# A change to a kernel

A Trainium2 kernel in raw Bass. Each change is traced through the code before it is run; then its result is given, and at the end why.

## The inputs

From the reference program:

~~~python
kernel_name = 'mk_prb_d1_jaxref_r8_34d001'
_drawn_inputs = setup_inputs
def setup_inputs(seed: int=0):
    np.random.seed(seed)
    _w = jnp.asarray
    def _L0_attn_setup():
        import jax, jax.numpy as jnp
        import numpy as np
        B, T, D = (1, 256, 512)
        H, G = (32, 8)
        HD = D // H
        REP = H // G
        KV_DIM = 2 * HD * G
        key = jax.random.key(seed)
        k0, k1, k2, k3 = jax.random.split(key, 4)
        x = jax.random.normal(k0, (B, T, D), dtype=jnp.float32)
        Wq = jax.random.normal(k1, (D, D), dtype=jnp.float32) * 0.02
        Wkv = jax.random.normal(k2, (D, KV_DIM), dtype=jnp.float32) * 0.02
        Wo = jax.random.normal(k3, (D, D), dtype=jnp.float32) * 0.02
        bo = jnp.zeros((D,), dtype=jnp.float32)
        return {'x': x, 'Wq': Wq, 'Wkv': Wkv, 'Wo': Wo, 'bo': bo}
    _L0_attn_in = _L0_attn_setup()
    def _L0_ffn_setup():
        import jax, jax.numpy as jnp
        import numpy as np
        H = 512
        I = 256
        E = 16
        TOPK = 4
        SI = 256
        key = jax.random.key(seed)
        ks = jax.random.split(key, 9)
        s = 0.02
        return {'hidden_states': jax.random.normal(ks[0], (2, 256, H), dtype=jnp.float32), 'gate_w': jax.random.normal(ks[1], (E, H), dtype=jnp.float32) * s, 'bias': jnp.zeros((E,), dtype=jnp.float32), 'Wg': jax.random.normal(ks[2], (E, I, H), dtype=jnp.float32) * s, 'Wu': jax.random.normal(ks[3], (E, I, H), dtype=jnp.float32) * s, 'Wd': jax.random.normal(ks[4], (E, H, I), dtype=jnp.float32) * s, 'Sg': jax.random.normal(ks[5], (SI, H), dtype=jnp.float32) * s, 'Su': jax.random.normal(ks[6], (SI, H), dtype=jnp.float32) * s, 'Sd': jax.random.normal(ks[7], (H, SI), dtype=jnp.float32) * s}
    _L0_ffn_in = _L0_ffn_setup()
    _d = {'L0_attn_x': _L0_attn_in['x'], 'L0_attn_Wq': _L0_attn_in['Wq'], 'L0_attn_Wkv': _L0_attn_in['Wkv'], 'L0_attn_Wo': _L0_attn_in['Wo'], 'L0_attn_bo': _L0_attn_in['bo'], 'L0_ffn_gate_w': _L0_ffn_in['gate_w'], 'L0_ffn_bias': _L0_ffn_in['bias'], 'L0_ffn_Wg': _L0_ffn_in['Wg'], 'L0_ffn_Wu': _L0_ffn_in['Wu'], 'L0_ffn_Wd': _L0_ffn_in['Wd'], 'L0_ffn_Sg': _L0_ffn_in['Sg'], 'L0_ffn_Su': _L0_ffn_in['Su'], 'L0_ffn_Sd': _L0_ffn_in['Sd']}
    _x0 = _d['L0_attn_x']
    _d['L0_attn_x'] = jax.random.normal(jax.random.fold_in(jax.random.key(seed), 1), (4, 256, 512), dtype=_x0.dtype)
    del _x0
    return _d
def setup_inputs(seed=0):
    import zlib
    import numpy as np
    out = dict(_drawn_inputs(seed))
    spreads = {'L0_attn_bo': (0.0, 0.1), 'L0_ffn_bias': (0.0, 0.53)}
    factors = {'L0_attn_Wq': 8.0,
     'L0_ffn_gate_w': 4.329,
     'L0_ffn_Wg': 3.313,
     'L0_ffn_Wu': 3.262,
     'L0_ffn_Wd': 3.241}
    for name, (base, spread) in spreads.items():
        noise = np.random.default_rng([zlib.crc32(name.encode()), seed]).standard_normal(out[name].shape)
        drawn = base * np.exp(spread * noise) if base else spread * noise
        out[name] = jnp.asarray(drawn.astype(out[name].dtype))
    for name, factor in factors.items():
        out[name] = (out[name] * factor).astype(out[name].dtype)
    return out
~~~

## The kernel

This version passes the check below. Parts that the changes do not touch are left out, as marked.

~~~python
from contextlib import ExitStack
import concourse.bass as bass
from concourse import mybir
F32 = mybir.dt.float32
F32R = mybir.dt.float32r
BF16 = mybir.dt.bfloat16
F16 = mybir.dt.float16
I32 = mybir.dt.int32
ALU = mybir.AluOpType
ACT = mybir.ActivationFunctionType
AX = mybir.AxisListType
P = 128
B, T, D = 4, 256, 512
NTOK = B * T
NT = NTOK // P
KD = D // P
H, G = 32, 8
HD = D // H
REP = H // G
QT = T // P
NE, TOPK, FI = 16, 4, 256
FK = FI // P
NSLOT = (TOPK * NTOK + (NE - TOPK) + NE * (P - 1)) // P
BESIDE = ((0, 1), (2,), (3,), (4, 5), (6,), (7, 8), (9,), (10, 11))
SPS = sum(len(s) for s in BESIDE)
assert B * SPS == NSLOT + 1 and SPS % 2 == 0
NCOL = 1 + NSLOT
WCOLS = KD * 2 * FI + FK * D
GUC = KD * 2 * FI
PARTS = (slice(0, GUC), slice(GUC, WCOLS))
HALVES = (slice(0, GUC // 2), slice(GUC // 2, GUC))
STEPS = HALVES + PARTS[1:]
VG = G * HD + NE
QROWS = 3 * HD
VCOL = 3 * HD + 1
QF = H * HD // P
SCALE = HD ** -0.5
BIG = 1.0e30
EPS = 1e-5
class Steps:
    def __init__(self, eng, sem):
        self.eng, self.sem, self.n = eng, sem, 0
    def did(self, instruction):
        instruction.then_inc(self.sem, 1)
        self.n += 1
    def wait(self):
        self.eng.wait_ge(self.sem, self.n)
def block_program(nc, x, wqk, wvg, wo, bo, ebias, wexp, out):
    table = nc.dram_tensor("slot_table", [P, NCOL * 2], F32, kind="Internal").ap()
    xn_rows = nc.dram_tensor("xn_rows", [NTOK + P, D], F32, kind="Internal").ap()
    q_parts = nc.dram_tensor("q_parts", [QF * P, 2, T], F32, kind="Internal").ap()
    k_parts = nc.dram_tensor("k_parts", [P, 2, NTOK], F32, kind="Internal").ap()
    ctx = ExitStack()
    with ctx:
        def sb(name, shape, dt):
            return ctx.enter_context(nc.sbuf_tensor(name, shape, dt))
        def sem(name):
            return ctx.enter_context(nc.semaphore(name))
# ... lines 59 to 86 left out
        zT = sb("zT", [P, 2, 2, FK, P], F32R)
        ysb = sb("ysb", [P, 2, D], F32)
        xflat = xn[:, :, :].rearrange("p t d -> p (t d)")
        pexp = xflat[:, 0:3072].rearrange("p (b n) -> p b n", b=2)
# ... lines 91 to 100 left out
        ctxs = sb("ctxs", [P, QT, D], F32)
        base = ctxs
        ctxT = stage[:, 0, :, :].rearrange("p f t -> p (f t)").bitcast(F32).rearrange("p (a k n) -> p a k n", a=QT, k=KD)
        stats = sb("stats", [P, NT, 6], F32)
# ... lines 105 to 111 left out
        mask16 = sb("mask16", [P, NT, NE], BF16)
        ecount = sb("ecount", [P, 6, NE], F32)
        sgt = sb("sgt", [P, NE, NT - 1], F32)
        scmp = xflat[:, 3072:3072 + NCOL * NE].rearrange("p (s e) -> p s e", e=NE)
        sexp = sb("sexp", [P, 2, NCOL], F32)
        sexp_i = sb("sexp_i", [P, 3, NCOL], I32)
        where = sb("where", [P, 3, NCOL], I32)
        dest_f = sb("dest_f", [P, NT, TOPK], F32)
        dest_i = sb("dest_i", [P, NT, TOPK], I32)
        tpos_i = sb("tpos_i", [P, 4, NT, TOPK], I32)
        pair = sb("pair", [P, NT, TOPK, 2], F32)
        psum = ctx.enter_context(nc.psum_tensor("psum", [P, 8, 512], F32))
        def bank(i, cols=512):
            return psum[:, i, 0:cols]
        def sems(names):
            return [sem(n) for n in names.split()]
        (const_ready, sqrt_in, sqrt_done, dve_step, pool_step, xn_ready, xnT_ps, xnT_sb, xn_stored, vg_ps, vg_done,
         rexp_done, mask_ready, ranks_ps, slots_known, pair_ready, table_zero, scattered, table_back,
         v_ready) = sems(
            "const_ready sqrt_in sqrt_done dve_step pool_step xn_ready xnT_ps xnT_sb xn_stored vg_ps vg_done "
            "rexp_done mask_ready ranks_ps slots_known pair_ready table_zero scattered table_back v_ready")
        (xt_ps, xt_high, xt_sb, gu_ps, th_done, z_done, zt_ps, zt_high, zt_sb, dn_ps, y_sb, shared_done,
         xs_high, xs_low, ws_high, ws_low, *w_ready_high_low) = sems(
            "xt_ps xt_high xt_sb gu_ps th_done z_done zt_ps zt_high zt_sb dn_ps y_sb shared_done "
            "xs_high xs_low ws_high ws_low gu_ready down_ready gu_high down_high gu_low down_low")
        w_ready, w_high, w_low = (w_ready_high_low[i:i + 2] for i in (0, 2, 4))
        (proj_ps, hi_done, lo_done, ones_set, max_ps, negm_done, nmT_ps, nmT_sb, nm_in, st_ps, exp_done, masked,
         hi16_done, lo16_done, pv_ps, csum_done, ctx_done, ct_ps, ct_sb, wo_ps, att_sb, att_out, k_out, stored) = sems(
            "proj_ps hi_done lo_done ones_set max_ps negm_done nmT_ps nmT_sb nm_in st_ps exp_done masked "
            "hi16_done lo16_done pv_ps csum_done ctx_done ct_ps ct_sb wo_ps att_sb att_out k_out stored")
        wvg_in, wqk_in, wo_in, small_in = sems("wvg_in wqk_in wo_in small_in")
        x_in = [sem(f"x_in{i}") for i in range(4)]
        we_in = [[sem(f"{part}_in{i}") for i in range(2)] for part in ("gu", "down")]
        base_in = [sem(f"base_in{i}") for i in range(2)]
        xg_in = [sem(f"xg_in{i}") for i in range(2)]
        y_out = [sem(f"y_out{i}") for i in range(2)]
        parts_out = [sem(f"parts_out{i}") for i in range(QF)]
        packed = [sem(f"packed{i}") for i in range(2)]
        def arrivals(e):
            return e // 2 + 1 + e % 2
        HALF_PACK = 6 * 16
        U1 = NT + 1
        GU, XT, DN, PV = 5, 6, 7, 4
        WO = (PV, 3)
        block = ctx.enter_context(nc.Block())
        def pack_half(eng, half, b):
            for row, (kpart, qpart) in enumerate(((0, 0), (1, 0), (0, 1))):
                base = 64 * half + HD * row
                eng.dma_start(k_pack[base:base + HD, :, :].rearrange("r c t -> r (c t)").bitcast(F32),
                              k_parts[2 * HD * b + half * HD:2 * HD * b + (half + 1) * HD, kpart, :]).then_inc(packed[half], 16)
                eng.dma_start(q_pack[base:base + HD, :, :].bitcast(F32),
                              q_parts[half * T:(half + 1) * T, qpart, :].rearrange("(h r) t -> r h t", r=HD)
                              ).then_inc(packed[half], 16)
        @block.sync
        def _(sp):
            for i in range(4):
                sp.dma_start(xn[:, 2 * i:2 * i + 2, :],
                             x[2 * i * P:(2 * i + 2) * P, :].rearrange("(t p) d -> p t d", p=P)).then_inc(x_in[i], 16)
            sp.dma_start(wvg_sb[:, :, :], wvg).then_inc(wvg_in, 16)
            sp.dma_start(ebias_sb[:, :], ebias.rearrange("(a n) -> a n", a=1).broadcast_to([P, NE])).then_inc(small_in, 16)
            sp.dma_start(bo_sb[:, :], bo.rearrange("(a n) -> a n", a=1).broadcast_to([P, D])).then_inc(small_in, 16)
            sp.dma_start(wqk_sb[:, :, :], wqk).then_inc(wqk_in, 16)
            def load_base(t):
                sp.dma_start(base[:, t % 2, :], x[t * P:(t + 1) * P, :]).then_inc(base_in[t % 2], 16)
            for part, cols in enumerate(PARTS):
                sp.dma_start(wraw[:, 1, cols], wexp[NE, :, cols]).then_inc(we_in[part][1], 16)
            for t in range(NT):
                sp.wait_ge(xn_ready, t + 1)
                sp.dma_start(xn_rows[t * P:(t + 1) * P, :], xn[:, t, :]).then_inc(xn_stored, 16)
            load_base(0)
            load_base(1)
            for c in range(B):
                sp.wait_ge(lo_done, c + 1)
                sp.dma_start(k_parts[:, :, c * T:(c + 1) * T], stage[:, :, c, :].bitcast(F32)).then_inc(k_out, 16)
            for f in range(QF):
                sp.wait_ge(lo_done, B + f + 1)
                sp.dma_start(q_parts[f * P:(f + 1) * P], stage[:, :, f, :].bitcast(F32)).then_inc(parts_out[f], 16)
            for part, cols in enumerate(PARTS):
                sp.dma_start(wraw[:, 0, cols], wexp[0, :, cols]).then_inc(we_in[part][0], 16)
            sp.wait_ge(k_out, 16 * B)
            sp.wait_ge(ones_set, 1)
            for half in range(2):
                for f in (2 * half, 2 * half + 1):
                    sp.wait_ge(parts_out[f], 16)
                pack_half(sp, half, 0)
            sp.dma_start(wo_sb[:, :, :], wo).then_inc(wo_in, 16)
            for part in range(2):
                sp.wait_ge(we_in[part][0], 16)
                sp.sem_inc(w_ready[part], 1)
            sp.wait_ge(ws_low, len(STEPS))
            for part, cols in enumerate(PARTS):
                sp.dma_start(wraw[:, 1, cols], wexp[1, :, cols]).then_inc(we_in[part][1], 16)
            for t in range(NT):
                sp.wait_ge(shared_done, t + 1)
                sp.dma_start(out[t * P:(t + 1) * P, :], base[:, t % 2, :]).then_inc(stored, 16)
                if t + 2 < NT:
                    sp.wait_ge(stored, 16 * (t + 1))
                    load_base(t + 2)
                if t == NT - 3:
                    sp.wait_ge(scattered, 16 * NT * TOPK)
                    sp.dma_start(tab[:, :, :].rearrange("p s c -> p (s c)"), table).then_inc(table_back, 16)
            def announce(part, e):
                sp.wait_ge(we_in[part][e % 2], 16 * arrivals(e))
                sp.sem_inc(w_ready[part], 1)
            def load(part, e):
                sp.wait_ge(w_low[part], (2 - part) * (e - 1))
                sp.dma_start(wraw[:, e % 2, PARTS[part]], wexp[e, :, PARTS[part]]).then_inc(we_in[part][e % 2], 16)
            announce(0, 1)
            for e in range(2, NE):
                load(0, e)
                if e > 2:
                    announce(1, e - 2)
                announce(0, e)
                if e > 2:
                    load(1, e - 1)
            announce(1, NE - 2)
            load(1, NE - 1)
            announce(1, NE - 1)
        @block.gpsimd
        def _(pool):
            own = Steps(pool, pool_step)
            pool.sem_inc(exp_done, 1)
            own.did(nc.gpsimd.memset(ident[:, :], 0.0))
            own.wait()
            own.did(nc.gpsimd.affine_select(out=ident[:, :], in_=ident[:, :], compare_op=ALU.not_equal, fill=1.0, base=0,
                                            pattern=[[-1, P]], channel_multiplier=1))
            own.wait()
            pool.sem_inc(const_ready, 1)
            own.did(nc.gpsimd.memset(ident_b[:, :], 0.0))
            own.did(nc.gpsimd.memset(mask_b[:, :], 0.0))
            own.did(nc.gpsimd.memset(before_b[:, :], 1.0))
            own.did(nc.gpsimd.memset(tab[:, :, 1], 0.0))
            own.did(nc.gpsimd.iota(tab[:, :, 0].bitcast(I32), pattern=[[0, NCOL]], base=NTOK, channel_multiplier=1))
            own.did(nc.gpsimd.memset(ones_b[:, :], 1.0))
            own.did(nc.gpsimd.memset(ones_f[:, :], 1.0))
            own.wait()
            own.did(nc.gpsimd.affine_select(out=ident_b[:, :], in_=ident_b[:, :], compare_op=ALU.not_equal, fill=1.0,
                                            base=0, pattern=[[-1, P]], channel_multiplier=1))
            own.did(nc.gpsimd.affine_select(out=mask_b[:, :], in_=mask_b[:, :], compare_op=ALU.is_ge, fill=-BIG, base=0,
                                            pattern=[[-1, P]], channel_multiplier=1))
            own.did(nc.gpsimd.affine_select(out=before_b[:, :], in_=before_b[:, :], compare_op=ALU.is_gt, fill=0.0, base=0,
                                            pattern=[[1, P]], channel_multiplier=-1))
            for m, step, base in ((kcount, 1, 1), (tile4, TOPK, 0), (lim, P, P), (siota, 1, -1)):
                own.did(nc.gpsimd.iota(m[:, :], pattern=[[step, m.shape[1]]], base=base, channel_multiplier=0,
                                       allow_small_or_imprecise_dtypes=True))
            for k in range(TOPK):
                own.did(nc.gpsimd.iota(pair[:, :, k, 0].bitcast(I32), pattern=[[P, NT]], base=0, channel_multiplier=1))
            own.wait()
            pool.sem_inc(const_ready, 1)
            pool.dma_start(table, tab[:, :, :].rearrange("p s c -> p (s c)")).then_inc(table_zero, 16)
            pool.wait_ge(small_in, 32)
            half_rows = NTOK + P // 2
            pool.dma_start(out[NTOK:half_rows, :], bo_sb[0:P // 2, :]).then_inc(y_out[0], 16)
            pool.dma_start(out[half_rows:NTOK + P, :], bo_sb[P // 2:P, :]).then_inc(y_out[1], 16)
            pool.dma_start(xn_rows[NTOK:NTOK + P, :], bo_sb[:, :]).then_inc(att_out, 16)
            pool.wait_ge(table_zero, 16)
            pool.wait_ge(pair_ready, 1)
            for j in range(NT):
                for k in range(TOPK):
                    nc.gpsimd.indirect_dma_start(
                        out=table.rearrange("p (s c) -> (p s) c", c=2),
                        out_offset=bass.IndirectOffsetOnAxis(ap=tpos_i[:, 3, j, k:k + 1], axis=0),
                        in_=pair[:, j, k, :], in_offset=None).then_inc(scattered, 16)
            pool.wait_ge(table_back, 16)
            pool.wait_ge(xn_stored, 16 * NT)
            def rows_of(s):
                return bass.IndirectOffsetOnAxis(ap=tab[:, s + 1, 0:1].bitcast(I32), axis=0)
            def gather(s, par, free):
                if free is not None:
                    pool.wait_ge(xt_ps, free)
                nc.gpsimd.indirect_dma_start(out=xg[:, par, :], out_offset=None, in_=xn_rows,
                                             in_offset=rows_of(s)).then_inc(xg_in[par], 16)
            def causal(b, g):
                pool.wait_ge(exp_done, G * b + g + 2)
                first = pexp[:, g % 2, 0:1024].rearrange("p (r q) -> p r q", r=REP)[:, :, 0:P]
                second = pexp[:, g % 2, 1024:1536].rearrange("p (r q) -> p r q", r=REP)
                for block_ in (first, second):
                    nc.gpsimd.affine_select(out=block_, in_=block_, compare_op=ALU.is_ge, fill=0.0, base=0,
                                            pattern=[[0, REP], [1, P]], channel_multiplier=-1).then_inc(masked, 1)
            def add_rows(b, j):
                s, par = SPS * b + (j - 1), 1 - j % 2
                pool.wait_ge(y_sb, s + 3)
                pool.wait_ge(y_out[1 - par], 8 * SPS * b + 16 * ((j + 1) // 2 + 1))
                if j == 0:
                    pool.wait_ge(att_out, 16 * b + 16)
                nc.gpsimd.indirect_dma_start(out=out, out_offset=rows_of(s), in_=ysb[:, par, :], in_offset=None,
                                             compute_op=ALU.add).then_inc(y_out[par], 16)
            def down_low(place, number):
                pool.wait_ge(w_high[1], number)
                nc.gpsimd.tensor_tensor(wsplit[:, place, 1, PARTS[1]], wraw[:, place, PARTS[1]],
                                        wsplit[:, place, 0, PARTS[1]].bitcast(F32), ALU.subtract).then_inc(w_low[1], 1)
            def down_low_of(s):
                number = pool.value_load(where[0:1, 2, s + 1:s + 2], min_val=0, max_val=NE)
                with pool.If(number > 0):
                    place = pool.value_load(where[0:1, 0, s + 1:s + 2], min_val=0, max_val=1)
                    down_low(bass.ds(place, 1), number)
                pool.end_ifs()
            def add_attention(b):
                pool.wait_ge(att_sb, QT * b + (QT + 1))
                pool.wait_ge(y_out[0], 8 * SPS * b + (8 * SPS + 16))
                pool.dma_start(out[T * b:T * (b + 1), :].rearrange("(t p) d -> p t d", p=P), att[:, :, :],
                               accum_op=ALU.add).then_inc(att_out, 16)
            def sequence(b, last):
                for g in range(G):
                    causal(b, g)
                    for j in BESIDE[g]:
                        if not (last and j + 3 >= SPS - 1):
                            gather(SPS * b + (j + 3), 1 - j % 2, SPS * b + (j + 2))
                        if not (last and j == SPS - 1):
                            down_low_of(SPS * b + j)
                        add_rows(b, j)
                add_attention(b)
            gather(0, 0, None)
            gather(1, 1, None)
            gather(2, 0, 1)
            down_low(0, 1)
            pool.wait_ge(att_out, 16)
            pool.wait_ge(stored, 16 * NT)
            for b in range(B):
                sequence(b, b == B - 1)
            pool.wait_ge(att_out, 16 * B + 16)
        @block.scalar
        def _(act):
            S = nc.scalar.activation
            act.sem_inc(y_sb, 1)
            act.sem_inc(w_high[0], 1)
            act.wait_ge(sqrt_in, 1)
            S(sm[:, 1, :], sm[:, 0, :], ACT.Sqrt).then_inc(sqrt_done, 1)
            for t in range(NT):
                act.wait_ge(xnT_ps, t + 1)
                S(xT[:, :, t * P:(t + 1) * P], bank(t % 2).rearrange("p (k n) -> p k n", k=KD),
                  ACT.Copy).then_inc(xnT_sb, 1)
            for t in range(NT):
                act.wait_ge(vg_ps, t + 1)
                S(vg_sb[:, t, :], bank(2 + t % 2, VG), ACT.Copy).then_inc(vg_done, 1)
            act.wait_ge(vg_done, NT)
            act.wait_ge(xn_stored, 16 * NT)
            S(rt[:, 0, :, :], vg_sb[:, :, G * HD:VG], ACT.Exp, scale=-1.0).then_inc(rexp_done, 1)
            def high_part(n, f, src):
                act.wait_ge(proj_ps, n + 1)
                S(stage[:, 0, f, :], src, ACT.Copy).then_inc(hi_done, 1)
            for n in range(B + QF):
                if n == B:
                    act.wait_ge(we_in[0][1], 16)
                    act.wait_ge(we_in[1][1], 16)
                    for cols in STEPS:
                        S(wsplit[:, 0, 0, cols], wraw[:, 1, cols], ACT.Copy).then_inc(ws_high, 1)
                    act.wait_ge(k_out, 16 * B)
                high_part(n, n % QF, bank(n % 4, T))
            def tanh(n, par):
                act.wait_ge(gu_ps, n + 1 - (n >= U1) if isinstance(n, int) else n)
                if not isinstance(n, int) or n >= 2:
                    act.wait_ge(z_done, n - 1)
                S(th[:, par, :], bank(GU, FI), ACT.Tanh, scale=0.5).then_inc(th_done, 1)
            def z_high(n, par, source=DN):
                act.wait_ge(zt_ps, n + 1)
                S(zT[:, par, 0, :, :], bank(source, FI).rearrange("p (k n) -> p k n", k=FK),
                  ACT.Copy).then_inc(zt_high, 1)
            def x_high(s, par):
                act.wait_ge(xt_ps, s + 1)
                S(xgT[:, par, 0, :, :], bank(XT).rearrange("p (k n) -> p k n", k=KD), ACT.Copy).then_inc(xt_high, 1)
            def weights_high(place, number, cols, part):
                act.wait_ge(w_ready[part], number)
                S(wsplit[:, place, 0, cols], wraw[:, place, cols], ACT.Copy).then_inc(w_high[part], 1)
# ... lines 376 to 390 left out
            def down_high(s):
                number = act.value_load(where[0:1, 2, s + 1:s + 2], min_val=0, max_val=NE)
                with act.If(number > 0):
                    place = act.value_load(where[0:1, 0, s + 1:s + 2], min_val=0, max_val=1)
                    weights_high(bass.ds(place, 1), number, PARTS[1], 1)
                act.end_ifs()
            def y_evac(b, j):
                s, par = SPS * b + (j - 1), 1 - j % 2
                act.wait_ge(dn_ps, s + (U1 + 1))
                act.wait_ge(y_out[par], 8 * SPS * b + 16 * (j // 2 + 1))
                S(ysb[:, par, :], bank(DN), ACT.Copy, scale=tab[:, s + 1, 1:2]).then_inc(y_sb, 1)
            def xs_high_part(n):
                S(xgT[:, n % 2, 0, :, :], xT[:, :, n * P:(n + 1) * P], ACT.Copy).then_inc(xs_high, 1)
            xs_high_part(0)
            xs_high_part(1)
            for n in range(NT):
                if n:
                    z_high(n - 1, (n - 1) % 2, XT)
                tanh(n, n % 2)
                if n + 2 < NT:
                    xs_high_part(n + 2)
            z_high(NT - 1, 1, XT)
            def minus_maxima(idx, half):
                act.wait_ge(nmT_ps, idx + 1)
                S(negmT[:, :], psum[0:QT * H // 2, 3, 0:P], ACT.Copy).then_inc(nmT_sb, 1)
                act.wait_ge(nmT_sb, idx + 1)
                for qt in range(QT):
                    act.dma_start(q_pack[64 * half + QROWS:64 * half + QROWS + 1, :, qt * P:(qt + 1) * P].bitcast(F32),
                                  negmT[qt * H // 2:(qt + 1) * H // 2, :].bitcast(F32)).then_inc(nm_in, 16)
            minus_maxima(0, 0)
            for i, cols in enumerate(STEPS):
                if i == 2:
                    act.wait_ge(dn_ps, NT)
                weights_high(0, 1, cols, i // 2)
            x_high(0, 0)
            act.wait_ge(slots_known, 1)
            act.wait_ge(v_ready, 1)
            act.wait_ge(table_back, 16)
            def numerators(b, g):
                act.wait_ge(st_ps, G * b + g + 1)
                act.wait_ge(lo16_done, G * b + g + 1)
                S(pexp[:, g % 2, :], psum[:, 0:3, :].rearrange("p a n -> p (a n)"), ACT.Exp,
                  scale=SCALE).then_inc(exp_done, 1)
            def high16(b, g):
                act.wait_ge(masked, 2 * (G * b + g + 1))
                act.wait_ge(pv_ps, G * b + g + 1)
                S(phi[:, g % 2, :], pexp[:, g % 2, :], ACT.Copy).then_inc(hi16_done, 1)
            def context_evac(b):
                for qt in range(QT):
                    act.wait_ge(ct_ps, QT * b + qt + 1)
                    S(ctxT[:, qt, :, :], bank(qt).rearrange("p (k n) -> p k n", k=KD), ACT.Copy).then_inc(ct_sb, 1)
            def sequence(b, last):
                for g in range(G):
                    if g == 4 and not last:
                        for f in (0, 1):
                            act.wait_ge(parts_out[f], 16 * b + 32)
                        pack_half(act, 0, b + 1)
                    numerators(b, g)
                    if g < QF and not last:
                        high_part(QF * b + (B + QF + g), g, bank(3, T))
                    for j in BESIDE[g]:
                        s = SPS * b + j
                        slot_parts(s, 1 - j % 2, not (last and j + 1 >= SPS - 1))
                        if j == BESIDE[g][-1] and (g == 3 or g == 7 and not last):
                            minus_maxima(2 * b + (g // 4 + 1), 1 - g // 4)
                        if not (last and j == SPS - 1):
                            tanh(s + U1, j % 2)
                        if j == BESIDE[g][0]:
                            high16(b, g)
                        if j == BESIDE[g][0] and g < QF and not last:
                            act.wait_ge(lo_done, QF * b + (B + QF + g + 1))
                            act.dma_start(q_parts[g * P:(g + 1) * P], stage[:, :, g, :].bitcast(F32)).then_inc(parts_out[g], 16)
                        if not (last and j == SPS - 1):
                            down_high(s)
                        y_evac(b, j)
                if not last:
                    for f in range(QF):
                        act.wait_ge(parts_out[f], 16 * b + 32)
                context_evac(b)
                if not last:
                    pack_half(act, 1, b + 1)
# ... lines 472 to 474 left out
        def _(dve):
            own = Steps(dve, dve_step)
            V = nc.vector
            def op(ins):
                own.did(ins)
                own.wait()
            dve.sem_inc(lo16_done, 2)
            dve.sem_inc(csum_done, 1)
            dve.sem_inc(att_sb, 1)
            own.did(V.memset(k_pack[32:64, :, :].bitcast(F32), 1.0))
            own.did(V.memset(k_pack[96:128, :, :].bitcast(F32), 1.0))
# ... lines 486 to 492 left out
            own.wait()
            V.tensor_scalar(sm[:, 0, :], mv[:, :, 1], EPS, None, ALU.add).then_inc(sqrt_in, 1)
            dve.wait_ge(sqrt_done, 1)
            op(V.reciprocal(sm[:, 2, :], sm[:, 1, :]))
            op(V.tensor_tensor(sm[:, 3, :], sm[:, 2, :], sm[:, 2, :], ALU.mult))
            op(V.tensor_tensor(sm[:, 4, :], sm[:, 3, :], sm[:, 0, :], ALU.mult))
            op(V.tensor_scalar(sm[:, 5, :], sm[:, 4, :], -0.5, 1.5, ALU.mult, ALU.add))
            op(V.tensor_tensor(sm[:, 6, :], sm[:, 5, :], sm[:, 2, :], ALU.mult))
            for t in range(NT):
                V.tensor_scalar(xn[:, t, :], xn[:, t, :], mv[:, t, 0:1], sm[:, 6, t:t + 1], ALU.subtract,
                                ALU.mult).then_inc(xn_ready, 1)
            def over_experts(a):
                return a.rearrange("p (t a) -> p t a", a=1).broadcast_to([P, NT, NE])
# ... lines 506 to 516 left out
            def low_part(n, f, src):
                dve.wait_ge(hi_done, n + 1)
                V.tensor_tensor(stage[:, 1, f, :], src, stage[:, 0, f, :].bitcast(F32), ALU.subtract).then_inc(lo_done, 1)
# ... lines 520 to 545 left out
            def per_choice(a):
                return a.rearrange("p t (a e) -> p t a e", a=1).broadcast_to([P, NT, TOPK, NE])
# ... lines 548 to 551 left out
            op(V.tensor_tensor(oh[:, 2], oh[:, 1], per_choice(rt[:, 13, :, :]), ALU.mult))
            op(V.tensor_reduce(pair[:, :, :, 1], oh[:, 2], AX.X, ALU.add))
            def ws_low_part(i):
                dve.wait_ge(ws_high, i + 1)
                V.tensor_tensor(wsplit[:, 0, 1, STEPS[i]], wraw[:, 1, STEPS[i]], wsplit[:, 0, 0, STEPS[i]].bitcast(F32),
                                ALU.subtract).then_inc(ws_low, 1)
# ... lines 558 to 563 left out
            def xs_low_part(n):
                dve.wait_ge(xs_high, n + 1)
                V.tensor_tensor(xgT[:, n % 2, 1, :, :], xT[:, :, n * P:(n + 1) * P],
                                xgT[:, n % 2, 0, :, :].bitcast(F32), ALU.subtract).then_inc(xs_low, 1)
# ... lines 568 to 575 left out
            op(V.tensor_tensor(sgt[:, :, :], ecount[:, 0, :].rearrange("p (e a) -> p e a", a=1).broadcast_to(by_limit),
                               lim[:, :].rearrange("p (a m) -> p a m", a=1).broadcast_to(by_limit), ALU.is_gt))
            op(V.tensor_reduce(ecount[:, 1, :], sgt[:, :, :], AX.X, ALU.add))
            op(V.tensor_scalar(ecount[:, 2, :], ecount[:, 1, :], 1.0, None, ALU.add))
            op(V.tensor_tensor_scan(ecount[:, 3, :], ones_f[:, 0:NE], ecount[:, 2, :], 0.0, ALU.mult, ALU.add))
            op(V.tensor_tensor(ecount[:, 4, :], ecount[:, 3, :], ecount[:, 2, :], ALU.subtract))
            op(V.tensor_scalar(ecount[:, 5, :], ecount[:, 4, :], 1.0, float(P), ALU.add, ALU.mult))
            op(V.tensor_tensor(rt[:, 1, :, :], bank(PV, NT * NE).rearrange("p (t e) -> p t e", t=NT),
                               ecount[:, 5, :].rearrange("p (a e) -> p a e", a=1).broadcast_to([P, NT, NE]), ALU.add))
            op(V.tensor_tensor(oh[:, 3], oh[:, 1], per_choice(rt[:, 1, :, :]), ALU.mult))
            op(V.tensor_reduce(dest_f[:, :, :], oh[:, 3], AX.X, ALU.add))
            op(V.tensor_copy(dest_i[:, :, :], dest_f[:, :, :]))
            own.did(V.tensor_scalar(tpos_i[:, 0], dest_i[:, :, :], 7, None, ALU.arith_shift_right))
            op(V.tensor_scalar(tpos_i[:, 1], dest_i[:, :, :], P - 1, None, ALU.bitwise_and))
            op(V.tensor_scalar(tpos_i[:, 2], tpos_i[:, 1], float(NCOL), None, ALU.mult))
            V.tensor_tensor(tpos_i[:, 3], tpos_i[:, 2], tpos_i[:, 0], ALU.add).then_inc(pair_ready, 1)
            def slot_experts():
                by_slot = [P, NCOL, NE]
                op(V.tensor_tensor(scmp[:, :, :], siota[:, :].rearrange("p (s a) -> p s a", a=1).broadcast_to(by_slot),
                                   ecount[:, 3, :].rearrange("p (a e) -> p a e", a=1).broadcast_to(by_slot), ALU.is_ge))
                op(V.tensor_reduce(sexp[:, 0, :], scmp[:, :, :], AX.X, ALU.add))
                op(V.tensor_scalar(sexp[:, 1, :], sexp[:, 0, :], float(NE - 1), None, ALU.min))
                op(V.tensor_copy(sexp_i[:, 0, :], sexp[:, 1, :]))
                own.did(V.tensor_scalar(where[:, 0, :], sexp_i[:, 0, :], 1, None, ALU.bitwise_and))
                own.did(V.tensor_scalar(where[:, 1, :], sexp_i[:, 0, :], 1.0, None, ALU.add))
                own.did(V.memset(sexp_i[:, 1, 0:1], 0))
                op(V.tensor_tensor(sexp_i[:, 1, 1:NCOL], sexp_i[:, 0, 1:NCOL], sexp_i[:, 0, 0:NCOL - 1], ALU.subtract))
                V.tensor_tensor(where[:, 2, :], where[:, 1, :], sexp_i[:, 1, :], ALU.mult).then_inc(slots_known, 1)
            val = vg_sb[:, :, 0:G * HD].rearrange("p t (g d) -> p t g d", g=G)
            res = [vres[:, c].rearrange("p t (g d) -> p t g d", g=G) for c in range(2)]
            vp = [v_pack[:, :, :, c * HD:(c + 1) * HD] for c in range(3)]
            def split_value(c):
                if c < 2:
                    op(V.tensor_copy(vp[c], val if c == 0 else res[c - 1]))
                    op(V.tensor_tensor(res[c], val if c == 0 else res[c - 1], vp[c], ALU.subtract))
                else:
                    V.tensor_copy(vp[c], res[c - 1]).then_inc(v_ready, 1)
            def gated(n, par):
                dve.wait_ge(th_done, n + 1 - (n >= U1) if isinstance(n, int) else n)
                if not isinstance(n, int) or n:
                    dve.wait_ge(z_done, n)
                own.did(V.scalar_tensor_tensor(out=zh[:, :], in0=th[:, par, :], scalar=1.0, in1=bank(GU, FI),
                                               op0=ALU.add, op1=ALU.mult))
                own.wait()
                if not isinstance(n, int) or n >= 2:
                    dve.wait_ge(zt_ps, n - 1)
                V.scalar_tensor_tensor(out=zz[:, par, :], in0=zh[:, :], scalar=0.5, in1=psum[:, GU, FI:2 * FI],
                                       op0=ALU.mult, op1=ALU.mult).then_inc(z_done, 1)
            def shared_out(n):
                dve.wait_ge(dn_ps, n + 1)
                dve.wait_ge(base_in[n % 2], 16 * (n // 2 + 1))
                V.tensor_tensor(base[:, n % 2, :], base[:, n % 2, :], bank(DN), ALU.add).then_inc(shared_done, 1)
            def z_low(n, par, source=DN):
                dve.wait_ge(zt_high, n + 1)
                V.tensor_tensor(zT[:, par, 1, :, :], bank(source, FI).rearrange("p (k n) -> p k n", k=FK),
                                zT[:, par, 0, :, :].bitcast(F32), ALU.subtract).then_inc(zt_sb, 1)
            def maxima(m, g):
                for qt in range(QT):
                    dve.wait_ge(max_ps, QT * m + qt + 1)
                    s_ = psum[:, 2 * qt:2 * qt + 2, :].rearrange("p a (r n) -> p (a r) n", r=2)[:, :, 0:(qt + 1) * P]
                    V.tensor_reduce(negm[:, g // 4, qt, REP * (g % 4):REP * (g % 4) + REP], s_, AX.X, ALU.max,
                                    negate=True).then_inc(negm_done, 1)
            for n in range(NT):
                if n:
                    z_low(n - 1, (n - 1) % 2, XT)
                gated(n, n % 2)
                if n + 2 < NT:
                    xs_low_part(n + 2)
                if n:
                    shared_out(n - 1)
                if n == 0:
                    slot_experts()
                if n % 2:
                    maxima(n // 2, n // 2)
                elif n < 6:
                    split_value(n // 2)
            z_low(NT - 1, 1, XT)
            shared_out(NT - 1)
            dve.wait_ge(stored, 16 * NT)
            dve.wait_ge(zt_ps, NT)
            dve.wait_ge(z_done, NT)
            V.memset(zz[:, 1, :], 0.0).then_inc(z_done, 1)
            def x_low(s, par):
                dve.wait_ge(xt_high, s + 1)
                V.tensor_tensor(xgT[:, par, 1, :, :], bank(XT).rearrange("p (k n) -> p k n", k=KD),
                                xgT[:, par, 0, :, :].bitcast(F32), ALU.subtract).then_inc(xt_sb, 1)
            def gu_low(place, number, half):
                dve.wait_ge(w_high[0], 2 * number + half)
                V.tensor_tensor(wsplit[:, place, 1, HALVES[half]], wraw[:, place, HALVES[half]],
                                wsplit[:, place, 0, HALVES[half]].bitcast(F32), ALU.subtract).then_inc(w_low[0], 1)
            def slot_parts(s, par, more):
                if not more:
                    z_low(s + (U1 - 1), par)
                    return
                number = dve.value_load(where[0:1, 2, s + 2:s + 3], min_val=0, max_val=NE)
                with dve.If(number > 0):
                    place = dve.value_load(where[0:1, 0, s + 2:s + 3], min_val=0, max_val=1)
                    x_low(s + 1, par)
                    z_low(s + (U1 - 1), par)
                    gu_low(bass.ds(place, 1), number, 0)
                    gu_low(bass.ds(place, 1), number, 1)
                with dve.Else():
                    x_low(s + 1, par)
                    z_low(s + (U1 - 1), par)
                dve.end_ifs()
            def low16(b, g):
                dve.wait_ge(hi16_done, G * b + g + 1)
                V.tensor_tensor(plo[:, g % 2, :], pexp[:, g % 2, :], phi[:, g % 2, :], ALU.subtract).then_inc(lo16_done, 1)
            def context(b, g):
                i = G * b + g
                dve.wait_ge(pv_ps, i + 3)
                sums = bank(PV, QT * REP * VCOL).rearrange("p (c n) -> p c n", c=QT * REP)
                own.did(V.reciprocal(den[:, :], sums[:, :, VCOL - 1]))
                V.tensor_reduce(csum[:, :, :], sums[:, :, 0:3 * HD].rearrange("p c (j d) -> p c d j", j=3), AX.X,
                                ALU.add).then_inc(csum_done, 1)
                own.wait()
                dve.wait_ge(csum_done, i + 2)
                V.tensor_tensor(ctxs[:, :, g * REP * HD:(g + 1) * REP * HD].rearrange("p a (r d) -> p a r d", r=REP),
                                csum[:, :, :].rearrange("p (a r) d -> p a r d", a=QT),
                                den[:, :].rearrange("p (a r c) -> p a r c", a=QT, c=1).broadcast_to([P, QT, REP, HD]),
                                ALU.mult).then_inc(ctx_done, 1)
                dve.wait_ge(ctx_done, i + 1)
            def attention_out(b):
                for qt in range(QT):
                    dve.wait_ge(wo_ps, QT * b + qt + 1)
                    if qt == 0:
                        dve.wait_ge(att_out, 16 * b + 16)
                    V.tensor_tensor(att[:, qt, :], bank(WO[qt]), bo_sb[:, :], ALU.add).then_inc(att_sb, 1)
            def sequence(b, last):
                for g in range(G):
                    if g < QF and not last:
                        low_part(QF * b + (B + QF + g), g, bank(3, T))
                    for j in BESIDE[g]:
                        s = SPS * b + j
                        slot_parts(s, 1 - j % 2, not (last and j + 1 >= SPS - 1))
                        if not (last and j == SPS - 1):
                            gated(s + U1, j % 2)
                        if j == BESIDE[g][0] and not (last and g >= 4):
                            maxima(G * b + (g + 4), (g + 4) % G)
                        if j == BESIDE[g][0]:
                            if g:
                                context(b, g - 1)
                            low16(b, g)
                    if g == G - 1:
                        context(b, g)
                attention_out(b)
# ... lines 722 to 727 left out
        def _(pe):
            MM, TR = nc.tensor.matmul, nc.tensor.transpose
            pe.sem_inc(pv_ps, 2)
            pe.wait_ge(const_ready, 1)
            for t in range(NT):
# ... lines 733 to 747 left out
            def project(dst, first, col):
                for k in range(KD):
                    last = MM(dst, wqk_sb[:, k, col:col + P],
                              xT[:, k, first:first + T], start=k == 0, stop=k == KD - 1)
                last.then_inc(proj_ps, 1)
# ... lines 753 to 773 left out
            def split_weights(place, part, c):
                if isinstance(place, int):
                    return wsplit[:, place, part, c:c + 512]
                return wsplit[:, bass.ds(place, 1), part, c:c + 512].rearrange("p a n -> p (a n)")
            def split_product(dst, lhs, place, first_col, tiles):
                products = [(k, a, w) for k in range(tiles) for a, w in ((0, 0), (0, 1), (1, 0))]
                for m, (k, a, w) in enumerate(products):
                    c = first_col + k * 512
                    last = MM(dst, lhs(a, k), split_weights(place, w, c),
                              start=m == 0, stop=m == len(products) - 1)
                return last
            def gate_up(par, place):
                split_product(bank(GU), lambda a, k: xgT[:, par, a, k, :], place, 0, KD).then_inc(gu_ps, 1)
            def z_transpose(n, par, to=DN):
                pe.wait_ge(z_done, n + 1)
                for k in range(FK):
                    last = TR(psum[:, to, k * P:(k + 1) * P], zz[:, par, k * P:(k + 1) * P], ident[:, :])
                last.then_inc(zt_ps, 1)
            def down(n, par, place):
                pe.wait_ge(zt_sb, n + 1)
                split_product(bank(DN), lambda a, k: zT[:, par, a, k, :], place, GUC, FK).then_inc(dn_ps, 1)
            def scores_for_max(b, m, g, lo_count=None):
                lo = 64 * (g // 4)
# ... lines 797 to 809 left out
            def maxima_transpose(steps, half):
                pe.wait_ge(negm_done, 2 * steps)
                TR(psum[0:QT * H // 2, 3, 0:P], negm[:, half, :, :].rearrange("p a h -> p (a h)"),
                   ident[:, :]).then_inc(nmT_ps, 1)
            pe.wait_ge(ws_low, 2)
            for n in range(NT):
# ... lines 816 to 826 left out
                if n:
                    pe.wait_ge(ws_low, 3)
                    if n >= 2:
                        pe.wait_ge(shared_done, n - 1)
                    down(n - 1, (n - 1) % 2, 0)
            maxima_transpose(4, 0)
            z_transpose(NT - 1, 1, XT)
            pe.wait_ge(shared_done, NT - 1)
            down(NT - 1, 1, 0)
            def scores(b, g, max_steps):
# ... lines 837 to 841 left out
                if g == 0:
                    pe.wait_ge(att_sb, QT * b + 1)
                rows = slice(lo, lo + QROWS + 1)
                for pr in range(2):
# ... lines 846 to 849 left out
            def weighted(b, g):
                i = G * b + g
                pe.wait_ge(lo16_done, i + 3)
                pe.wait_ge(csum_done, i + 1)
                for qt in range(QT):
                    for r in range(REP):
                        c = (qt * REP + r) * VCOL
                        parts = [(p_, kt) for kt in range(qt + 1) for p_ in (phi, plo)]
                        for m, (p_, kt) in enumerate(parts):
                            col = r * T + qt * P if kt == 0 else 2 * 512 + r * P
                            last = MM(psum[:, PV, c:c + VCOL], p_[:, g % 2, col:col + P],
                                      v_pack[:, QT * (g % B) + kt, 2 * b + g // B, 0:VCOL],
                                      start=m == 0, stop=m == len(parts) - 1, skip_group_check=True)
                last.then_inc(pv_ps, 1)
            def output_projection(b, nm_count):
                pe.wait_ge(ctx_done, G * (b + 1))
                pe.wait_ge(exp_done, G * (b + 1) + 1)
                for qt in range(QT):
                    for k in range(KD):
                        last = TR(psum[:, qt, k * P:(k + 1) * P], ctxs[:, qt, k * P:(k + 1) * P], ident[:, :])
                    last.then_inc(ct_ps, 1)
                pe.wait_ge(nmT_sb, nm_count)
                for qt in range(QT):
                    pe.wait_ge(ct_sb, QT * b + qt + 1)
                    for k in range(KD):
                        last = MM(bank(WO[qt]), ctxT[:, qt, k, :], wo_sb[:, k, :], start=k == 0, stop=k == KD - 1)
                    last.then_inc(wo_ps, 1)
            def rows_transpose(s, par, count):
                pe.wait_ge(xg_in[par], count)
                if not isinstance(s, int) or s:
                    pe.wait_ge(xt_sb, s)
                for k in range(KD):
                    last = TR(psum[:, XT, k * P:(k + 1) * P], xg[:, par, k * P:(k + 1) * P], ident[:, :])
                last.then_inc(xt_ps, 1)
# ... lines 884 to 886 left out
            pe.wait_ge(v_ready, 1)
            pe.wait_ge(shared_done, NT)
            def sequence(b, last):
                s0 = SPS * b
                def expert_of(s):
                    return (pe.value_load(where[0:1, 0, s + 1:s + 2], min_val=0, max_val=1),
                            pe.value_load(where[0:1, 1, s + 1:s + 2], min_val=1, max_val=NE))
                prev = expert_of(s0 - 1)
                for g in range(G):
                    scores(b, g, G * b + (min(g + 4, G) if last else g + 4))
                    if g < QF and not last:
                        project(bank(3, T), T * (b + 1), g * P)
                    for j in BESIDE[g]:
                        s, first = s0 + j, j == BESIDE[g][0]
                        real = not (last and j == SPS - 1)
                        if real:
                            place, number = expert_of(s)
                        if not (last and j + 1 >= SPS - 1):
                            rows_transpose(s + 1, 1 - j % 2, 8 * SPS * b + 16 * ((j + 1) // 2 + 1))
                        pe.wait_ge(y_sb, s + 1)
                        z_transpose(s + (U1 - 1), 1 - j % 2)
                        if j == BESIDE[g][-1] and (g == 3 or g == 7 and not last):
                            maxima_transpose(G * b + (g + 5), 1 - g // 4)
                        if real:
                            pe.wait_ge(w_low[0], 2 * number)
                            pe.wait_ge(xt_sb, s + 1)
                            gate_up(j % 2, place)
                        if first and not (last and g >= 4):
                            pe.wait_ge(exp_done, G * b + g + 2)
                            half = 1 - g // 4
                            if g % 4 == 0:
                                pe.wait_ge(packed[half], HALF_PACK * (b + 2 - half))
                            scores_for_max(b, G * b + (g + 4), (g + 4) % G,
                                           QF * b + (B + QF + g + 1) if g < QF and not last else None)
                        pe.wait_ge(w_low[1], prev[1])
                        down(s + (U1 - 1), 1 - j % 2, prev[0])
                        if first:
                            if g:
                                weighted(b, g - 1)
                        elif g == G - 1:
                            weighted(b, g)
                        if real:
                            prev = place, number
                output_projection(b, 2 * b + (2 if last else 3))
            for b in range(B):
                sequence(b, b == B - 1)
def kernel(**inputs):
# ... lines 934 to 937 left out
    def by_rows(w):
        return w.reshape(-1, P, w.shape[-1]).transpose(1, 0, 2)
# ... lines 940 to 958 left out
    args = [nc.dram_tensor(name, v.shape, mybir.dt.from_np(v.dtype), kind="ExternalInput").ap() for name, v in laid.items()]
    out = nc.dram_tensor("out", (NTOK + P, D), F32, kind="ExternalOutput").ap()
# ... lines 961 to 964 left out
~~~

## The check

Each version is built for the chip and then run in the instruction-level simulator with its race detector on. The run must end, and the outputs must be finite and agree with the reference within bounds. A version can fail by a data race, a semaphore race, a deadlock, NaN or inf, wrong values, a read of memory that it has not written, or a refusal by the build. The simulator fills memory that was never written with NaN and refuses most reads of bytes that still belong to an earlier tile. The race detector takes semaphore waits and drains, with what follows from them, as order. Queue order serves between TensorE's matmuls and transposes, except in the row-tile case below; on another engine it does not order a compute instruction's write after an earlier compute instruction's read, whatever the distance. It also counts as data races, when nothing orders them, two engines on one PSUM bank and 32-partition quadrant, reads included; two matmuls from different row tiles of one tiling mode into one bank and quadrant; and two Pool instructions in which different Q7 cores both read or both write the same 16 partitions, the cores being counted from each operand's start partition. A wait on an engine's compute instruction covers its earlier compute instructions. Most reads of SBUF or PSUM bytes last written under another tensor's name are refused, padding included.

## Change 1, to the kernel above

~~~diff
--- before.py
+++ after.py
@@ -136,13 +136,14 @@
             "xs_high xs_low ws_high ws_low gu_ready down_ready gu_high down_high gu_low down_low")
         w_ready, w_high, w_low = (w_ready_high_low[i:i + 2] for i in (0, 2, 4))
         (proj_ps, hi_done, lo_done, ones_set, max_ps, negm_done, nmT_ps, nmT_sb, nm_in, st_ps, exp_done, masked,
-         hi16_done, lo16_done, pv_ps, csum_done, ctx_done, ct_ps, ct_sb, wo_ps, att_sb, att_out, k_out, stored) = sems(
+         hi16_done, lo16_done, pv_ps, csum_done, ctx_done, ct_ps, ct_sb, wo_ps, att_sb, att_out, k_out) = sems(
             "proj_ps hi_done lo_done ones_set max_ps negm_done nmT_ps nmT_sb nm_in st_ps exp_done masked "
-            "hi16_done lo16_done pv_ps csum_done ctx_done ct_ps ct_sb wo_ps att_sb att_out k_out stored")
+            "hi16_done lo16_done pv_ps csum_done ctx_done ct_ps ct_sb wo_ps att_sb att_out k_out")
         wvg_in, wqk_in, wo_in, small_in = sems("wvg_in wqk_in wo_in small_in")
         x_in = [sem(f"x_in{i}") for i in range(4)]
         we_in = [[sem(f"{part}_in{i}") for i in range(2)] for part in ("gu", "down")]
         base_in = [sem(f"base_in{i}") for i in range(2)]
+        stored = [sem(f"stored{i}") for i in range(2)]
         xg_in = [sem(f"xg_in{i}") for i in range(2)]
         y_out = [sem(f"y_out{i}") for i in range(2)]
         parts_out = [sem(f"parts_out{i}") for i in range(QF)]
@@ -203,10 +204,9 @@
                 sp.dma_start(wraw[:, 1, cols], wexp[1, :, cols]).then_inc(we_in[part][1], 16)
             for t in range(NT):
                 sp.wait_ge(shared_done, t + 1)
-                sp.dma_start(out[t * P:(t + 1) * P, :], base[:, t % 2, :]).then_inc(stored, 16)
                 if t + 2 < NT:
-                    sp.wait_ge(stored, 16 * (t + 1))
                     load_base(t + 2)
+                sp.dma_start(out[t * P:(t + 1) * P, :], ysb[:, t % 2, :]).then_inc(stored[t % 2], 16)
                 if t == NT - 3:
                     sp.wait_ge(scattered, 16 * NT * TOPK)
                     sp.dma_start(tab[:, :, :].rearrange("p s c -> p (s c)"), table).then_inc(table_back, 16)
@@ -326,7 +326,8 @@
             gather(2, 0, 1)
             down_low(0, 1)
             pool.wait_ge(att_out, 16)
-            pool.wait_ge(stored, 16 * NT)
+            for each in stored:
+                pool.wait_ge(each, 8 * NT)
             for b in range(B):
                 sequence(b, b == B - 1)
             pool.wait_ge(att_out, 16 * B + 16)
@@ -426,6 +427,8 @@
             act.wait_ge(slots_known, 1)
             act.wait_ge(v_ready, 1)
             act.wait_ge(table_back, 16)
+            for each in stored:
+                act.wait_ge(each, 8 * NT)
             def numerators(b, g):
                 act.wait_ge(st_ps, G * b + g + 1)
                 act.wait_ge(lo16_done, G * b + g + 1)
@@ -624,7 +627,9 @@
             def shared_out(n):
                 dve.wait_ge(dn_ps, n + 1)
                 dve.wait_ge(base_in[n % 2], 16 * (n // 2 + 1))
-                V.tensor_tensor(base[:, n % 2, :], base[:, n % 2, :], bank(DN), ALU.add).then_inc(shared_done, 1)
+                if n >= 2:
+                    dve.wait_ge(stored[n % 2], 16 * (n // 2))
+                V.tensor_tensor(ysb[:, n % 2, :], base[:, n % 2, :], bank(DN), ALU.add).then_inc(shared_done, 1)
             def z_low(n, par, source=DN):
                 dve.wait_ge(zt_high, n + 1)
                 V.tensor_tensor(zT[:, par, 1, :, :], bank(source, FI).rearrange("p (k n) -> p k n", k=FK),
@@ -651,7 +656,6 @@
                     split_value(n // 2)
             z_low(NT - 1, 1, XT)
             shared_out(NT - 1)
-            dve.wait_ge(stored, 16 * NT)
             dve.wait_ge(zt_ps, NT)
             dve.wait_ge(z_done, NT)
             V.memset(zz[:, 1, :], 0.0).then_inc(z_done, 1)
~~~

### Trace

1. Hunks in order.
 - The single semaphore `stored` leaves both the unpack tuple and the name string. A list `stored = [stored0, stored1]` is created.
 - In SP's t loop, `sp.wait_ge(stored, 16 * (t + 1))` goes. `load_base(t + 2)` now precedes the store, and the store reads `ysb[:, t % 2, :]` and increments `stored[t % 2]`.
 - Pool waits for both semaphores at `8 * NT`.
 - ACT gains the same two waits after `table_back`.
 - `shared_out` writes `ysb[:, n % 2, :]` instead of `base`, and waits on `stored[n % 2]` from n = 2.
 - DVE's `dve.wait_ge(stored, 16 * NT)` before the `zz` memset goes.

2. Names and counts. The first tuple line holds 12 names and the second now holds 11; the string also holds 12 + 11, so the unpack of 23 matches. One semaphore is removed and two are added, and the printed lists come to roughly ninety, against the 256 on the core, of which some are reserved. No tensor is added, so SBUF does not grow.

3. Operands of the new add. `ysb` is `[P, 2, D]` F32, so `ysb[:, n % 2, :]` is [128, 512], the shape of `base[:, n % 2, :]` and of `bank(DN)`. One input is in SBUF and one in PSUM, which meets the PSUM page's limit of one PSUM tensor input for VectorE. The store into `out[t*P:(t+1)*P, :]` has the same shape. Legal.

4. Is `base` overwritten while it is still read? `load_base(t + 2)` writes `base[:, t % 2]` after `sp.wait_ge(shared_done, t + 1)`. That increment sits on the add of `shared_out(t)`, the only reader of that slot now that the store reads `ysb`. For t = 0, `shared_done` 1 means base slot 0 was read; for t = 5, the value 6 frees slot 1 for tile 7. The removed wait protected the store's read of `base`, which no longer exists. Closed.

5. Does the loaded tile reach its add? `shared_out(n)` waits `base_in[n % 2]` for `16 * (n // 2 + 1)`: n = 0 needs 16, n = 6 needs 64. Loads 0, 2, 4, 6 give 64 on `base_in[0]`. Load 2 is issued only after `shared_done` 1, which follows the wait on load 0, so two loads on one semaphore are never in flight together.

6. Is `ysb` rewritten while a store still reads it? `shared_out(2)` waits `stored[0]` at 16, given by store 0. `shared_out(4)` needs 32, from stores 0 and 2. `shared_out(7)` needs `16 * 3 = 48` on `stored[1]`, from stores 1, 3 and 5. Could a partial count from two stores satisfy a wait early, as the DMA page warns? Store 2 is issued after `shared_done` 3, whose add came after `stored[0] >= 16`; hence store 0 had fully landed. The same holds for every pair of one parity. No mixed increments.

7. Is there a cycle? SP at t = 5 issues `load_base(7)`, then store 5, and only then waits `scattered` for 512. `shared_out(7)` needs store 5, already issued. `scattered` needs Pool's 32 indirect DMAs, which wait for `table_zero` and `pair_ready`; `pair_ready` is incremented by DVE before its shared loop. Pool reaches its new `stored` waits after issuing the scatter, the gathers and `down_low(0, 1)`. The last waits for ACT's `w_high[1]`, which ACT raises after `dn_ps` NT and before its own `stored` waits. PE's `down(7)` needs `shared_done` 7, which needs no later ACT step. Final counts are 4 stores of 16 per parity, 64 = `8 * NT`. All waits are met.

8. Who touches `ysb` next? ACT's `y_evac(0, 0)` has s = -1 and par = 1, and writes `ysb[:, 1]`; j = 1 writes `ysb[:, 0]`. Both lie in ACT's `sequence`, after the new loop `for each in stored: act.wait_ge(each, 8 * NT)`. At 64 on each, every store has landed, so its read of `ysb` is finished, and each store came after its DVE write. So DVE's writes and the DMA's reads are ordered before ACT's writes. Pool's `add_rows(0, 0)` reads `ysb[:, 1]` after `y_sb` reaches 2: one from ACT's seed, one from the evacuation. Closed on both slots.

9. What did the removed DVE wait cover? `base` is `ctxs`, and `context` writes it. The stores no longer read it. What of the adds' reads of `base` on the same engine? `context(0, 0)` waits `pv_ps` 3, which with the seed of 2 is `weighted(0, 0)` on PE. PE waits `shared_done` NT before its `sequence`, so all eight reads are done. The loads of tiles 6 and 7 are covered by `base_in`. The chain replaces the removed wait.

10. Did that wait also order DVE's own `where` for its `value_load`? `slot_experts()` runs at n = 0 before `gated(1)`, and `dve.wait_ge(z_done, NT)` covers `gated(7)` and everything earlier on DVE. The memset of `zz[:, 1]` keeps `zt_ps` and `z_done`. Fine.

11. Did it cover anything transitively, such as `scattered`? DVE's later printed writes are `xgT`, `zT`, `wsplit`, `plo`, `csum`, `den`, `att`, `negm`, not `pair` or `tpos_i`. `plo` waits `hi16_done`, which waits `masked`, issued by Pool after its `stored` waits. Lines 722 to 727 and parts of the allocations are left out, so aliases there are not visible.

12. PSUM bank DN: `shared_out(n)` still reads it before `shared_done`, and PE's `down` waits `shared_done`; `z_transpose(8)` into DN follows `shared_done` NT. Unchanged order.

13. DRAM `out`: rows are stored by SP and later accumulated by Pool. Pool waits for both `stored` at 64 before `sequence`, so the plain writes precede every accumulate; a rerun of step 7's counts gives exactly that.

14. No fault was found. The riskiest new access is ACT's first write to `ysb` after the shared stores, closed by `act.wait_ge(each, 8 * NT)`; next is the DVE rewrite, closed by `dve.wait_ge(stored[n % 2], 16 * (n // 2))`. The forecast is a pass, with a small reserve for left-out aliases.

Verdict before the run: it passes the check (chance of passing: 93 in 100).

### Result

The version passed the check. It also gave the right result on a Trainium2 chip.

## Why change 1 passed

A near version failed with a semaphore race:

~~~text
SemaphoreRace: DVE (I-8655) waits for semaphore $165 stored >= 16, which can be met by SP (I-126) (incremented it to 16) and also by SP (I-129) (incremented it to 32): on hardware the wait may pass after either.
~~~

From that version to this one:

~~~diff
--- before.py
+++ after.py
@@ -137,11 +137,12 @@
         w_ready, w_high, w_low = (w_ready_high_low[i:i + 2] for i in (0, 2, 4))
         (proj_ps, hi_done, lo_done, ones_set, max_ps, negm_done, nmT_ps, nmT_sb, nm_in, st_ps, exp_done, masked,
-         hi16_done, lo16_done, pv_ps, csum_done, ctx_done, ct_ps, ct_sb, wo_ps, att_sb, att_out, k_out, stored) = sems(
+         hi16_done, lo16_done, pv_ps, csum_done, ctx_done, ct_ps, ct_sb, wo_ps, att_sb, att_out, k_out) = sems(
             "proj_ps hi_done lo_done ones_set max_ps negm_done nmT_ps nmT_sb nm_in st_ps exp_done masked "
-            "hi16_done lo16_done pv_ps csum_done ctx_done ct_ps ct_sb wo_ps att_sb att_out k_out stored")
+            "hi16_done lo16_done pv_ps csum_done ctx_done ct_ps ct_sb wo_ps att_sb att_out k_out")
         wvg_in, wqk_in, wo_in, small_in = sems("wvg_in wqk_in wo_in small_in")
         x_in = [sem(f"x_in{i}") for i in range(4)]
         we_in = [[sem(f"{part}_in{i}") for i in range(2)] for part in ("gu", "down")]
         base_in = [sem(f"base_in{i}") for i in range(2)]
+        stored = [sem(f"stored{i}") for i in range(2)]
         xg_in = [sem(f"xg_in{i}") for i in range(2)]
         y_out = [sem(f"y_out{i}") for i in range(2)]
@@ -206,5 +207,5 @@
                 if t + 2 < NT:
                     load_base(t + 2)
-                sp.dma_start(out[t * P:(t + 1) * P, :], ysb[:, t % 2, :]).then_inc(stored, 16)
+                sp.dma_start(out[t * P:(t + 1) * P, :], ysb[:, t % 2, :]).then_inc(stored[t % 2], 16)
                 if t == NT - 3:
                     sp.wait_ge(scattered, 16 * NT * TOPK)
@@ -326,5 +327,6 @@
             down_low(0, 1)
             pool.wait_ge(att_out, 16)
-            pool.wait_ge(stored, 16 * NT)
+            for each in stored:
+                pool.wait_ge(each, 8 * NT)
             for b in range(B):
                 sequence(b, b == B - 1)
@@ -426,5 +428,6 @@
             act.wait_ge(v_ready, 1)
             act.wait_ge(table_back, 16)
-            act.wait_ge(stored, 16 * NT)
+            for each in stored:
+                act.wait_ge(each, 8 * NT)
             def numerators(b, g):
                 act.wait_ge(st_ps, G * b + g + 1)
@@ -626,5 +629,5 @@
                 dve.wait_ge(base_in[n % 2], 16 * (n // 2 + 1))
                 if n >= 2:
-                    dve.wait_ge(stored, 16 * (n - 1))
+                    dve.wait_ge(stored[n % 2], 16 * (n // 2))
                 V.tensor_tensor(ysb[:, n % 2, :], base[:, n % 2, :], bank(DN), ALU.add).then_inc(shared_done, 1)
             def z_low(n, par, source=DN):
~~~

The riskiest place is the reuse of the two `ysb` slots while stores may still be reading them. `shared_out(n)` now rewrites `ysb[:, n % 2, :]`, and what keeps it right is `dve.wait_ge(stored[n % 2], 16 * (n // 2))`, with the stores incrementing `stored[t % 2]`. For n = 2 the wait is `stored[0] >= 16`, which only store 0 can supply: store 2 is issued after `shared_done` reaches 3, and that add itself follows the wait. Each parity therefore has one store in flight at a time.

The near version kept one `stored` with `dve.wait_ge(stored, 16 * (n - 1))`. There stores 0 and 1 could both be in flight when n = 2 waited for 16. The message names this pair: the DVE wait for `stored >= 16` can be met by SP (I-126) and also by SP (I-129). The rule comes from the message and agrees with the DMA page: increments of two DMAs in flight can together fill a count below their total, so reaching that count does not show that the earlier one landed.

Later reuse is closed by ACT's `for each in stored: act.wait_ge(each, 8 * NT)`, 64 on each, before `y_evac`; Pool's same loop orders the plain stores into `out` before the accumulating writes.

The trace in hindsight. Step 6 decided it: it ran the waits 16, 32 and 48 and showed that same-parity stores, which share a semaphore, never overlap in flight; in the near version stores 0 and 1 shared one and could overlap. Step 8 closes the hand-over to ACT.

Steps 4 and 9 hold: `shared_out(t)` is the only reader of a tile loaded into `base`; `output_projection` later transposes `ctxs`, the same tensor, but only after `context` has rewritten it. Step 2's 12 + 11 names recount correctly, as does 64 in step 7.

Step 11's list of DVE's later printed writes is incomplete: it leaves out `ctxs`, which `context` writes and step 9 had covered, and also `stage`, which `low_part` writes, and `zh` and `zz`, which `gated` writes. The pass settles its doubt about unseen aliases for the checker; the chip run gave the right result.

To carry over. When a buffer with two slots is reused behind DMA stores, check whether two stores in flight increment the semaphore that the rewrite waits on; one semaphore per slot, with the next store of that slot issued after the wait, keeps the count unambiguous.
